# A change to a kernel

A Trainium2 kernel in raw Bass. Each change is traced through the code before it is run; then its result is given, and at the end why.

## The inputs

From the reference program:

~~~python
kernel_name = 'mk_conv_preact_d4_conv_nchw128_4a3cc7'
~~~

The reference program's inputs, by name, type and shape:

~~~text
x: float32 [8, 128, 64, 64]
L0_conv_conv_w: float32 [64, 64, 3, 3]
L0_conv_conv_b: float32 [64]
L0_conv_expand_w: float32 [64, 128]
L0_conv_concat_w: float32 [128, 64]
L0_conv_concat_b: float32 [64]
L0_conv_ln_g: float32 [64]
L0_conv_ln_b: float32 [64]
L0_conv_in_w: float32 [64, 256]
L0_conv_in_b: float32 [256]
L0_conv_conv1d_w: float32 [3, 128]
L0_conv_conv1d_b: float32 [128]
L0_conv_xproj_w: float32 [128, 36]
L0_conv_dt_w: float32 [4, 128]
L0_conv_dt_b: float32 [128]
L0_conv_A_log: float32 [128, 16]
L0_conv_D_ssm: float32 [128]
L0_conv_out_w: float32 [128, 64]
L0_conv_out_b: float32 [64]
L1_conv_w_down: float32 [128, 128, 9]
L1_conv_w_up: float32 [128, 128, 9]
L1_conv_w_right: float32 [128, 128, 9]
L1_conv_w_left: float32 [128, 128, 9]
L2_conv_w1: float32 [128, 128, 5, 1]
L2_conv_w3: float32 [128, 1, 3, 1]
L2_conv_w4: float32 [128, 3, 1, 8]
L3_conv_offset_w: float32 [27, 128, 3, 3]
L3_conv_offset_b: float32 [27]
L3_conv_dcn_w: float32 [128, 128, 3, 3]
L3_conv_dcn_b: float32 [128]
L3_conv_gamma: float32 [128]
L3_conv_beta: float32 [128]
~~~

## The kernel

This version passes the check below. Parts that the changes do not touch are left out, as marked.

~~~python
from contextlib import ExitStack
import concourse.bass as bass
import numpy as np
from concourse import mybir
F32 = mybir.dt.float32
F32R = mybir.dt.float32r
U32 = mybir.dt.uint32
ALU = mybir.AluOpType
ACT = mybir.ActivationFunctionType
AX_X = mybir.AxisListType.X
P = 128
B, H, W = 8, 64, 64
HW = H * W
CH = 512
NCH = HW // CH
ROWS = CH // W
HALF = 64
NS = 16
PADH, PADW = 3, 2
HP, WP = H + 2 * PADH, W + 2 * PADW
TAPS = 9
K1, K3, GT = 5, 3, 3
K7 = K1 + K3 - 1
CREDIT = 32
def after(eng, sem, k, lag=0):
    eng.wait_ge(sem, k + (1 + CREDIT - lag))
# ... lines 27 to 47 left out
def group_norm_scales(nc, ctx_outer, G, summed=False):
    with ExitStack() as ctx:
        tag = G.tag
        mv = ctx.enter_context(nc.sbuf_tensor(f"gn_mv{tag}", [P, B, 2], F32))
        moments = ctx.enter_context(nc.sbuf_tensor(f"gn_moments{tag}", [P, 2, B], F32))
        mean = ctx.enter_context(nc.sbuf_tensor(f"gn_mean{tag}", [P, 2, B], F32))
        var = ctx.enter_context(nc.sbuf_tensor(f"gn_var{tag}", [P, B], F32))
        ps = ctx.enter_context(nc.psum_tensor(f"gn_ps{tag}", [P, 2, B], F32))
# ... lines 56 to 58 left out
        with nc.Block() as block:
            @block.vector
            def _(dve):
                if summed:
                    for half in (4, 2, 1):
# ... lines 64 to 66 left out
                        nc.vector.tensor_tensor(x[:, :, 0:half], x[:, :, 0:half], x[:, :, half:2 * half], ALU.add).then_inc(s_step, 1)
# ... lines 68 to 70 left out
                else:
# ... lines 72 to 74 left out
                    nc.vector.tensor_copy(moments[:, 0, :], mv[:, :, 0]).then_inc(s_step, 1)
                    nc.vector.tensor_tensor(var[:], mv[:, :, 0], mv[:, :, 0], ALU.mult).then_inc(s_step, 1)
                    dve.wait_ge(s_step, S + B + 2)
                    nc.vector.tensor_tensor(moments[:, 1, :], mv[:, :, 1], var[:], ALU.add).then_inc(s_step, 1)
                dve.wait_ge(s_ps, done + 1)
                nc.vector.tensor_copy(mean[:], ps[:]).then_inc(s_step, 1)
# ... lines 81 to 85 left out
                nc.vector.reciprocal(G.rstd[:], mv[:, :, 0]).then_inc(s_step, 1)
                dve.wait_ge(s_step, S + B + 7)
                nc.vector.scalar_tensor_tensor(G.shift[:], mean[:, 0, :], -1.0, G.rstd[:], ALU.mult, ALU.mult).then_inc(s_step, 1)
                dve.wait_ge(s_step, S + B + 8)
            @block.tensor
            def _(pe):
                pe.wait_ge(s_step, S + B + 3)
                nc.tensor.matmul(ps[:].rearrange("p a b -> p (a b)"), G.group_mean, moments[:].rearrange("p a b -> p (a b)"),
                                 start=True, stop=True).then_inc(s_ps, 1)
            @block.scalar
            def _(act):
                act.wait_ge(s_step, S + B + 6)
# ... lines 98 to 106 stand in the diff
        def sem(name):
            return ctx.enter_context(nc.semaphore(name))
        weights2 = Layer2Weights(nc, G, outer, ctx)
# ... lines 110 to 120 stand in the diff
        s_raw, s_whi, s_wlo = sem("p_raw_landed"), sem("p_w_hi"), sem("p_w_lo")
        s_conv = [sem(f"p_conv{s}") for s in range(NG)]
        s_half = [sem(f"p_half_copied{s}") for s in range(NG)]
        s_sum = [sem(f"p_sum{s}") for s in range(NG)]
        s_new = [sem(f"p_new{s}") for s in range(NG)]
# ... lines 126 to 154 stand in the diff
                clear = G.ring[0:W + 1, HW // (4 * P):, :]
                pool.memset(clear.rearrange("p r e -> p (r e)"), 0.0).then_inc(s_zero, 1)
                weights2.make(pool)
                pool.wait_ge(s_zero, 1)
                flat_clear = clear.rearrange("p r e -> p (r e)")
                second = G.table[1, 0:(W + 1) * (W + 1), :].rearrange("(y x) e -> y (x e)", x=W + 1)
# ... lines 161 to 164 left out
            def _(act):
                def split(d):
                    if d >= 2:
                        for s in range(NG):
                            act.wait_ge(s_conv[s], LINES * (d - 1))
# ... lines 170 to 196 stand in the diff
                                normalise(s, t + 1, 1)
                                copy_half(0, t, s)
                    for s in range(NG):
                        copy_half(0, LINES, s)
                first_sweep()
                for d in range(1, 4):
                    for s in range(NG):
                        act.wait_ge(s_new[s], LINES * d)
                        act.wait_ge(s_lo[s], H * d)
                        round_line(d, 0, s)
                    if d + 1 < 4:
                        split(d + 1)
# ... lines 209 to 214 stand in the diff
                    pe.wait_ge(s_wlo, d + 1)
# ... lines 216 to 229 stand in the diff
            def _(dve):
                def rest_of_line(d, t, s):
                    dve.wait_ge(s_hi[s], t + (1 + H * d))
                    dve.tensor_tensor(lo[s], line(d, s, t), hi[s].bitcast(F32),
                                      ALU.subtract).then_inc(s_lo[s], 1)
                def add_first_x1(t):
                    dve.wait_ge(s_lo[0], t + (1 + H * 3))
                    x = line(3, 0, t)[:, 0, :]
                    dve.tensor_tensor(x, x, first_x1[:, :, t * -1 + (H - 1)], ALU.add).then_inc(s_added, 1)
                for d in range(4):
                    for s in range(NG):
                        rest_of_line(d, 0, s)
                    if d == 3:
                        dve.wait_ge(G.first_x1_landed, 16)
                    with dve.Fori(1, H) as t:
                        for s in range(NG):
# ... lines 246 to 252 stand in the diff
                            dve.scalar_tensor_tensor(line(d, s, t), inflow, 0.0, line(d, s, t), ALU.max,
                                                     ALU.add).then_inc(s_new[s], 1)
                            dve.wait_ge(s_new[s], t + LINES * d)
# ... lines 256 to 258 left out
                for s in range(NG):
                    dve.wait_ge(s_lo[s], 4 * H)
                add_first_x1(H - 1)
                dve.wait_ge(s_added, H)
class Layer2Weights:
    def __init__(self, nc, G, outer, ctx):
        def sb(where, name, shape):
            return where.enter_context(nc.sbuf_tensor(name, shape, F32))
        self.G = G
        G.w7, G.edge, G.w4 = sb(outer, "l2_w7", [P, K7, P]), sb(outer, "l2_edge", [P, 4, P]), sb(outer, "l2_w4", [P, GT, P])
        self.w1, self.w3 = sb(ctx, "l2_w1", [P, K1, P]), sb(ctx, "l2_w3", [P, K3, P])
        self.w4g, self.tmp = sb(ctx, "l2_w4g", [P, GT, 8]), sb(ctx, "l2_tmp", [P, P])
        self.landed = ctx.enter_context(nc.semaphore("c_weights_landed"))
        self.made = ctx.enter_context(nc.semaphore("c_weights_made"))
# ... lines 273 to 301 left out
def load_images_and_weights(nc, G, T, x_dram, clear):
    with ExitStack() as ctx:
        def sb(name, shape, dt=F32):
            return ctx.enter_context(nc.sbuf_tensor(name, shape, dt))
# ... lines 306 to 315 left out
        ps = ctx.enter_context(nc.psum_tensor("w_ps", [P, 8, P], F32))
        s_zero, s_ld, s_mm, s_v, s_hw, s_st = [ctx.enter_context(nc.semaphore(f"w0_{n}"))
                                               for n in ("zero", "landed", "products", "made", "halves_landed", "stats")]
        s_exp = ctx.enter_context(nc.semaphore("w0_exponential"))
        concat_b, ln_g, ln_b, out_b, d_ssm = (cols[:, k:k + 1] for k in range(5))
        c1w = cols[:, 5:8]
        with nc.Block() as block:
            @block.gpsimd
            def _(pool):
# ... lines 325 to 334 left out
            def _(sp):
                sp.dma_start(G.small[:], G.d["small"]).then_inc(s_ld, 16)
                for b in range(4):
                    sp.dma_start(G.X[:, b, :], x_dram[b]).then_inc(G.x_landed[b], 16)
# ... lines 339 to 358 left out
            def _(pe):
# ... lines 360 to 370 left out
            def _(act):
# ... lines 372 to 374 left out
            def _(dve):
# ... lines 376 to 414 left out
        with nc.Block() as block:
            @block.sync
            def _(sp):
# ... lines 418 to 421 left out
def layer0(nc, G, x_dram, x1_dram, c_dram):
# ... lines 423 to 426 left out
    KEEP = G.KEEP
    with ExitStack() as ctx:
        def sb(name, shape, dt=F32):
            return ctx.enter_context(nc.sbuf_tensor(name, shape, dt))
# ... lines 431 to 469 left out
        pf = [ctx.enter_context(nc.psum_tensor(f"m_pf{i}", [P, CH], F32)) for i in range(2)]
# ... lines 471 to 477 left out
        def sem(name):
            q = ctx.enter_context(nc.semaphore("m_" + name))
            credited.append(q)
            return q
        s.p1, s.sq, s.var, s.lnv, s.rstd, s.u = (sem(n) for n in ("p1", "sq", "var", "lnv", "rstd", "u"))
# ... lines 483 to 485 left out
        s.dterm, s.y, s.out, s.fin, s.add = (sem(n) for n in ("dterm", "y", "out", "fin", "add"))
        s.B, s.dA, s.U, s.S, s.HC, s.sum = (sem(n) for n in ("B", "dA", "U", "S", "HC", "sum"))
# ... lines 488 to 508 left out
        def front_pe(g, b, c, what):
# ... lines 510 to 518 left out
            if what in ("tap 0", "tap 1", "tap 2"):
# ... lines 520 to 525 left out
                mm = pe.matmul(pf[0][:], T.scan_in[rows, j, :], un[rows, par, j:j + CH], start=(j == 0), stop=(j == 2))
# ... lines 527 to 539 left out
        def front_act(g, b, c, what):
            act, par = nc.scalar, c % 2
            if what == "norm":
# ... lines 543 to 545 left out
                def tokens(part, first, last):
                    return act.activation(xnc[part, c % 4, first:last], xa[part, par, first:last], ACT.Identity,
                                          bias=G.shift[part, bass.ds(b, 1)], scale=G.rstd[part, bass.ds(b, 1)])
# ... lines 549 to 559 left out
            if what == "pad":
# ... lines 561 to 563 left out
                def rows(part, first, last):
                    return act.activation(xn[part, par, first:last, 1:1 + W], xb[part, par, first:last, :], ACT.Identity,
                                          bias=T.shift_hw[part, bass.ds(b, 1)], scale=T.scale_hw[part, bass.ds(b, 1)])
# ... lines 567 to 651 left out
        def program(eng, at, chunk, front, finish, before=lambda: None):
            def parts(n, one_ahead, two_ahead):
# ... lines 654 to 674 left out
        with nc.Block() as block:
            @block.sync
            def _(sp):
# ... lines 678 to 685 left out
                def x_hw(g, b, c):
                    after(sp, s.xn, g, 2)
                    top, bottom = int(c == 0), int(c == NCH - 1)
                    first, last = c * ROWS - 1 + top, (c + 1) * ROWS + 1 - bottom
# ... lines 690 to 768 left out
            def _(pe):
                def sum_state(g, n):
# ... lines 771 to 773 left out
                    pe.matmul(pY[:], G.ident, hc[:, n % NHC, :], start=False, stop=(n == NS - 1),
                              skip_group_check=True).then_inc(s.sum, 1)
# ... lines 776 to 817 left out
            def _(act):
# ... lines 819 to 862 left out
            def _(pool):
# ... lines 864 to 870 left out
                def result(g):
# ... lines 872 to 874 left out
                    pool.tensor_tensor(res[:, c % 2, :], res[:, c % 2, :], fin[:], ALU.add).then_inc(s.add, 1)
# ... lines 876 to 886 left out
            def _(dve):
# ... lines 888 to 891 left out
                def chunk(g, b, c, prev, parts_ahead):
# ... lines 893 to 899 left out
                    for n in range(NS):
# ... lines 901 to 907 left out
                        dve.tensor_tensor_scan(h[:, n, :], dA[:, n % NDA, :], pB[:, n % NB, :],
                                               T.zero[:, 0:1] if c == 0 else h[:, n, CH - 1:CH],
                                               ALU.mult, ALU.add).then_inc(s.S, 1)
# ... lines 911 to 916 left out
def layers2_and_3(nc, G, x1_dram, x3_dram, out):
    E = W + 1
    NT = CH // P
    NG = TAPS * NT
# ... lines 921 to 924 left out
    GN = 11
    NM = 13
    NO = 3 * TAPS
    QUAD, QUADS = 32, P // 32
    NCLEAR = -(-E * 2 * P // ((RING - HW // (4 * P)) * 4 * P))
    SPAN = 2 * P
    ROUNDS = E * E // SPAN + 1
    TILES = 4
# ... lines 933 to 936 left out
    L_PE, L_ROWS, L_GATE, L_UPDATE = {}, {}, {}, {}
# ... lines 938 to 943 left out
    NORM_AT = max(L_UPDATE)
    T_AT = NORM_AT + 6
    STEPS = ((0, 5), (5, 9), (9, NM))
    T_TABLE = {T_AT + 2 * m: m for m in range(ROUNDS)}
    T_TILE = {at + 1: m for at, m in T_TABLE.items()}
    FIRST_CHUNK_AT = T_AT + 6 + len(STEPS)
    T_PE, T_ROWS, T_OFFS, T_TURN, T_MASK, T_INDEX = {}, {}, {}, {}, {}, {}
    for i in range(NCH):
        at = T_AT + NT * i
        for j in range(TAPS):
            T_PE.setdefault(at + (0, 2, 3)[j // QUADS], []).append((i, j))
        T_ROWS[at - 1] = i
        T_OFFS[at + 4] = i
        T_TURN[at + 5] = i
        T_MASK[at + 6] = i
        for n, steps in enumerate(STEPS):
            T_INDEX[at + 6 + n] = (i, steps)
    ALL = NCH * TAPS
    NORM_STEPS = ((0, (0, 5)), (2, (5, 9)), (3, (9, GN)))
# ... lines 963 to 968 stand in the diff
            return ctx.enter_context(nc.sbuf_tensor(name, shape, dt))
        def sem(name):
            return ctx.enter_context(nc.semaphore(name))
        table = G.table
        base = sb("d_base", [P, 2, NCH, NG])
# ... lines 974 to 979 left out
        with ExitStack() as ctx2:
            def sb2(name, shape, dt=F32):
                return ctx2.enter_context(nc.sbuf_tensor(name, shape, dt))
            def bank(name, shape):
                return ctx2.enter_context(nc.psum_tensor(name, shape, F32))
            xn2 = sb2("l2_xn", [P, 2, ROWS + 2 * PADH, WP])
# ... lines 986 to 989 left out
            mom, gm = sb2("d_moments", [P, 2]), sb2("d_group_moments", [P, 2])
            t3 = sb2("d_gn_tmp", [P, 2])
            norms = sb2("d_norms", [P, 2, 2])
            x1 = gate
            xn = sb2("d_xn", [P, 2, (ROWS + 3) * E + 2])
            om_s = sb2("d_om", [P, CH])
            tT = sb2("d_tT", [P, 2, 4 * P])
            mask = sb2("d_mask", [P, NG])
            V, F, T1 = (sb2(f"d_{n}", [P, 2, NG]) for n in ("V", "F", "T1"))
            I = sb2("d_I", [P, 2, NG], mybir.dt.int32)
            WT = sb2("d_WT", [P, 2, 2, NG])
            J = sb2("d_J", [P, NG])
            tb = sb2("d_table_base", [P, 1])
            IDX = sb2("d_idx", [P, NCH, NG], U32)
            W4 = sb2("d_w4", [P, NCH, NG * 4])
            idx_now = sb2("d_idx_now", [P, 2, NG], U32)
# ... lines 1006 to 1015 stand in the diff
            ps_out = bank("d_ps_out", [P, CH])
            s_offs = sem("d_offsets_out")
            s_omT = sem("d_offsets_turned")
# ... lines 1019 to 1021 left out
            s_math = sem("d_index_steps")
# ... lines 1023 to 1030 left out
            s_gn, s_gm, s_sd = sem("d_gn_steps"), sem("d_gn_moments"), sem("d_gn_deviation")
            s_xn, s_conv, s_mask = sem("d_xn_ready"), sem("d_offsets_summed"), sem("d_mask")
            credited = (s_offs, s_omT, s_tabT, s_tT, s_math, s_mix, s_turn, s_samp, s_dcn, s_out, s_xn2, s_t4, s_gate,
                        s_t3, s_prod, s_x, s_st2, s_add, s_st1, s_gn, s_gm, s_sd, s_xn, s_conv, s_mask)
# ... lines 1035 to 1040 left out
            def table_bank(s, m):
                return ps_b if s.sampling or m % 2 == 0 else ps_s[0]
            s_wnow, s_inow, s_r0, s_st = sem("d_w_now"), sem("d_idx_now"), sem("d_corner0"), sem("d_stats")
# ... lines 1044 to 1053 stand in the diff
                    self.adding = preparing and adding
                    self.q = p + 1
                def ahead(self, at, n):
                    if self.preparing and n in at:
                        return self.q, at[n]
                    if self.sampling and n + ALL in at:
                        return self.p, at[n + ALL]
# ... lines 1061 to 1069 left out
            with nc.Block() as block:
                @block.sync
                def _(sp):
                    def load_x1(q, i):
# ... lines 1074 to 1076 left out
                        sp.dma_start(x1[:], x1_dram[:, bass.ds(CH * gA, CH)]).then_inc(s_x1, 16)
                    for s in credited:
                        sp.sem_inc(s, CREDIT)
                    sp.sem_inc(s_add, NCH)
                    for dst, n in ((base[:].rearrange("p a c k -> p (a c k)"), "base"), (off_w[:], "off_w"),
# ... lines 1082 to 1087 stand in the diff
                        sp.dma_start(table[a, E * E:E * E + 1, :], xn[0:1, 0, 0:2 * P]).then_inc(s_border, 16)
                    sp.wait_ge(s_const, 16 * 7)
                    def image(s):
# ... lines 1091 to 1096 stand in the diff
                                     x3_dram[bass.ds(q, 1)].rearrange("o p f -> p (o f)"),
                                     G.X[:, q, :]).then_inc(s_x3, 16)
                        if s.adding:
                            load_x1(q + 1, 0)
                        flat = table[q % 2]
# ... lines 1102 to 1107 stand in the diff
                                sp.dma_start(flat[SPAN * m:SPAN * (m + 1), :].rearrange("(p s) e -> p (s e)", s=2),
                                             table_tile(s, m)).then_inc(s_tab[m % TILES], 16)
                            else:
# ... lines 1111 to 1119 left out
                def _(pool):
# ... lines 1121 to 1148 left out
                def _(act):
                    act.wait_ge(s_zero, 4)
                    def rows(dst, ready, p, c, above, below, side, scale, bias):
# ... lines 1152 to 1156 left out
                        lo = above if top else 0
# ... lines 1158 to 1160 left out
                        act.activation(dst[:, lo:lo + n, side:side + W], XV[:, p, first:first + n, :],
                                       ACT.Identity, bias=bias, scale=scale).then_inc(ready, 1)
# ... lines 1163 to 1167 left out
                    def keep_output(gG):
                        act.wait_ge(s_dcn, TAPS * gG + (TAPS + CREDIT))
                        apart(act, s_passed_act)
                        act.activation(XF[:, bass.ds(CH * gG, CH)], ps_out[:], ACT.Identity,
                                       bias=vecs[:, 0:1]).then_inc(s_out, 1)
                    def sample(s, c, k):
# ... lines 1174 to 1180 left out
                        for t in range(NT):
                            m = NT * k + t
                            r0 = act.activation(R[:, k % 3, t, :], ring[:, m % RING, 0:P], ACT.Copy,
                                                scale=w_now[:, c % 2, 4 * m:4 * m + 1])
# ... lines 1185 to 1191 left out
                    def deviation(q, which):
                        after(act, s_gn, GN * (2 * q + which) + 8)
                        act.activation(t3[:, 1:2], t3[:, 0:1], ACT.Sqrt, bias=G.eps5[:, 0:1]).then_inc(s_sd, 1)
                    def prepare(s, n):
# ... lines 1196 to 1223 left out
                        if s.preparing and n in T_TILE:
                            q, m = s.q, T_TILE[n]
                            after(act, s_tabT, ROUNDS * q + m)
                            before = m - (2 if s.sampling else TILES)
# ... lines 1228 to 1236 left out
                        if s.ahead(T_MASK, n):
# ... lines 1238 to 1240 left out
                            act.wait_ge(s_math, NM * gT + CREDIT)
# ... lines 1242 to 1256 left out
                def _(pe):
                    def contract(gG, k):
                        pe.wait_ge(s_samp, TAPS * gG + (k + 1 + CREDIT))
                        if k == 0:
                            pe.wait_ge(s_out, gG + CREDIT)
                        pe.matmul(ps_out[:], dcn_w[:, k, :], samp[:, k % 3, :], start=(k == 0),
                                  stop=(k == TAPS - 1)).then_inc(s_dcn, 1)
                    def gate_tap(q, i, k):
# ... lines 1265 to 1270 left out
                        mm = pe.matmul(ps_b[:].rearrange("p t (h w) -> p (t h) w", w=W), w4[:, k, :],
                                       xn2[:, i % 2, PADH:PADH + ROWS, 2 * k:2 * k + W], start=(k == 0), stop=(k == GT - 1))
                        if k == GT - 1:
                            mm.then_inc(s_t4, 1)
                    def column_tap(q, i, j):
# ... lines 1276 to 1288 left out
                        mm = pe.matmul(o3, w7[:, j, :], xn2[:, i % 2, j:j + ROWS, PADW:PADW + W],
                                       start=(j == 0), stop=(j == K7 - 1), skip_group_check=True)
                        if j == K7 - 1:
                            mm.then_inc(s_t3, 1)
                    def turn_table(s, q, m):
# ... lines 1294 to 1300 left out
                        for later in range(2):
                            for dy in range(2):
                                first = SPAN * m - E * (ROWS * i - 1) + E * dy + later
                                turned = pe.transpose(table_bank(s, m)[:, 2 * later + dy, :],
                                                      xn[:, i % 2, first:first + each * (P - 1) + 1:each], G.ident)
                        turned.then_inc(s_tabT, 1)
                    def offset_tap(q, i, tap):
# ... lines 1308 to 1314 left out
                        at = E * (1 + ki) + kj
                        quad = tap % QUADS
                        mm = pe.matmul(ps_a[QUAD * quad:QUAD * (quad + 1), :], off_w[:, tap, :],
                                       xn[:, i % 2, at:at + ROWS * E].rearrange("p (h w) -> p h w", w=E)[:, :, 0:W],
                                       start=(tap < QUADS), stop=(tap + QUADS >= TAPS))
                        if tap == TAPS - 1:
                            mm.then_inc(s_conv, 1)
                    def sample(s, c, k):
                        gG = NCH * s.p + c
                        pe.wait_ge(s_samp, TAPS * gG + (k - 3 + 1 + CREDIT))
                        after(pe, s_mix, TAPS * gG + k)
                        for t in range(NT):
                            turned = pe.transpose(ps_s[k % 3][:, t, :], R[:, k % 3, t, :], G.ident)
                        turned.then_inc(s_turn, 1)
                        if k >= BEHIND:
# ... lines 1330 to 1335 stand in the diff
                    def prepare(s, n):
                        if s.preparing:
                            for i, j in L_PE.get(n, ()):
# ... lines 1339 to 1341 left out
                                    column_tap(s.q, i, j - GT)
                            if n == NORM_AT + 1:
                                group_moments(s.q, 1)
# ... lines 1345 to 1350 stand in the diff
                            if n in T_TABLE:
                                turn_table(s, s.q, T_TABLE[n])
                            for i, tap in T_PE.get(n, ()):
                                offset_tap(s.q, i, tap)
                        if s.ahead(T_TURN, n):
                            q, i = s.ahead(T_TURN, n)
# ... lines 1357 to 1362 stand in the diff
                            turned.then_inc(s_omT, 1)
                    def image(s):
                        for n in range(ALL):
# ... lines 1366 to 1371 stand in the diff
                            contract(B * NCH - 1, k)
                    passes(pe, image, end=end)
                @block.vector
                def _(dve):
                    def update(q, i):
# ... lines 1377 to 1383 left out
                        apart(dve, s_passed_dve)
                        x = G.X[:, q, CH * i:CH * (i + 1)]
                        dve.tensor_tensor(x, x, gate[:], ALU.add).then_inc(s_x, 1)
# ... lines 1387 to 1394 stand in the diff
                            apart(dve, s_passed_dve)
                            dve.tensor_tensor(x, x, x1[:], ALU.add).then_inc(s_add, 1)
                        after(dve, s_add, gA)
                        apart(dve, s_passed_dve)
                        dve.bn_stats(SF[:, gA, :], x).then_inc(s_st1, 1)
                    def image_norm(q, which, first, last):
                        step_0, norm = GN * (2 * q + which), norms[:, which, :]
                        def do(step, make, alone=False):
                            if not first <= step < last:
                                return
                            after(dve, s_gn, step_0 + step, 1)
                            if alone:
                                apart(dve, s_passed_dve)
                            make().then_inc(s_gn, 1)
# ... lines 1409 to 1425 left out
                    def next_table(s):
                        dve.wait_ge(s_math, NM * NCH * s.q + CREDIT)
                        dve.tensor_scalar(tb[:], tb[:], -1.0, float(E * E + 1), ALU.mult, ALU.add).then_inc(s_tb, 1)
                        dve.wait_ge(s_tb, s.q)
                        apart(dve, s_passed_dve)
                    def indices(q, i, first, last):
                        gT = NCH * q + i
                        def do(step, make):
                            if not first <= step < last:
                                return
                            dve.wait_ge(s_math, NM * gT + (step + CREDIT))
                            make().then_inc(s_math, 1)
# ... lines 1438 to 1459 left out
                    def next_chunk(p, c):
                        gG = NCH * p + c
                        dve.wait_ge(s_math, NM * gG + (NM + CREDIT))
                        dve.tensor_copy(idx_now[:, c % 2, :], IDX[:, c, :]).then_inc(s_inow, 1)
                        dve.tensor_copy(w_now[:, c % 2, :], W4[:, c, :]).then_inc(s_wnow, 1)
                    def statistics(gG):
                        dve.wait_ge(s_out, gG + (1 + CREDIT))
# ... lines 1467 to 1493 left out
                    def prepare(s, n):
                        if s.preparing:
# ... lines 1496 to 1499 left out
                            for later, steps in NORM_STEPS:
                                if n == NORM_AT + later:
                                    image_norm(s.q, 1, *steps)
                                if s.adding and n == FIRST_NORM_AT + later:
# ... lines 1504 to 1512 left out
                        if not s.sampling and n == FIRST_CHUNK_AT:
                            next_chunk(0, 0)
                    def image(s):
# ... lines 1516 to 1521 stand in the diff
                            dve.sem_inc(s_acc, -NG * NCH)
                    for i in range(NCH):
                        add_x1(0, i)
                    for _, steps in NORM_STEPS:
# ... lines 1526 to 1528 left out
        HB = HW // 2
        mv = sb("b_mv", [P, 2])
        std = sb("b_std", [P, 1])
        scale, shift = sb("b_scale", [P, 1]), sb("b_shift", [P, 1])
# ... lines 1533 to 1537 left out
        with nc.Block() as block:
            @block.vector
            def _(dve):
                dve.bn_aggr(mv[:], G.stats[:].rearrange("p b c s -> p (b c s)")).then_inc(s_step, 1)
                dve.wait_ge(s_std, 1)
                dve.reciprocal(scale[:], std[:]).then_inc(s_step, 1)
                dve.wait_ge(s_step, 2)
                dve.tensor_tensor(scale[:], scale[:], vecs[:, 1:2], ALU.mult).then_inc(s_step, 1)
                dve.wait_ge(s_step, 3)
                dve.tensor_tensor(mv[:, 1:2], mv[:, 0:1], scale[:], ALU.mult).then_inc(s_step, 1)
                dve.wait_ge(s_step, 4)
                dve.tensor_tensor(shift[:], vecs[:, 2:3], mv[:, 1:2], ALU.subtract).then_inc(s_step, 1)
                for n in range(2 * B):
# ... lines 1551 to 1556 left out
                    dve.tensor_tensor(x, x, x3[:, n % 4, :], ALU.add).then_inc(s_sum, 1)
            @block.scalar
            def _(act):
                act.wait_ge(s_step, 1)
                act.activation(std[:], mv[:, 1:2], ACT.Sqrt, bias=G.eps5[:, 0:1]).then_inc(s_std, 1)
                act.wait_ge(s_step, 5)
                for n in range(2 * B):
# ... lines 1564 to 1566 left out
                    act.activation(z[:, n % 2, :], G.X[:, b, h * HB:(h + 1) * HB], ACT.Identity,
                                   bias=shift[:, 0:1], scale=scale[:, 0:1]).then_inc(s_z, 1)
            @block.gpsimd
            def _(pool):
# ... lines 1571 to 1576 left out
            def _(sp):
                for n in range(2 * B):
                    b, h = n // 2, n % 2
                    sp.wait_ge(s_sum, n + 1)
                    sp.dma_start(out[b][:, h * HB:(h + 1) * HB], G.X[:, b, h * HB:(h + 1) * HB]).then_inc(s_stored, 16)
                sp.wait_ge(s_stored, 16 * 2 * B)
def build_program(nc, d, out):
    class G:
        pass
    G.d = d
# ... lines 1587 to 1589 left out
    with ExitStack() as ctx:
        def sb(name, shape, dt=F32):
            return ctx.enter_context(nc.sbuf_tensor(name, shape, dt))
        G.X = sb("X", [P, B, HW])
        G.stats = sb("stats", [P, B, NCH, 6])
        G.sums = sb("sums", [P, B, 2, NCH])
        G.small = sb("small", [P, 4 * P + 32])
        G.ident = G.small[:, 0:P]
        G.group_mean = G.small[:, P:2 * P]
        G.mean64 = G.small[:, 2 * P:3 * P]
        G.centre = G.small[:, 3 * P:4 * P]
        G.pick = G.small[:, 4 * P:4 * P + 32]
        G.eps5 = sb("eps5", [P, 1])
        G.rstd = sb("rstd", [P, B])
        G.shift = sb("shift", [P, B])
        G.gn_sems = [ctx.enter_context(nc.semaphore(n)) for n in ("gn_step", "gn_group_moments", "gn_std")]
        G.gn_done = 0
        G.KEEP, G.NI, G.RING = 2, 4, 12
        G.x_landed = [ctx.enter_context(nc.semaphore(f"x_landed{b}")) for b in range(B)]
        for n, stage in (("L0", lambda: layer0(nc, G, d["x"], x1, c_rows)), ("L1", lambda: layer1(nc, G, ctx, x1)),
                         ("L2", lambda: layers2_and_3(nc, G, x1, x3, out))):
            G.tag = n
            if n == "L1":
                G.ring = sb("d_ring", [P, G.RING, 4 * P])
                G.first_x1_landed = ctx.enter_context(nc.semaphore("first_x1_landed"))
# ... lines 1615 to 1669 left out
~~~

## The check

Each version is built for the chip and then run in the instruction-level simulator with its race detector on. The run must end, and the outputs must be finite and agree with the reference within bounds. A version can fail by a data race, a semaphore race, a deadlock, NaN or inf, wrong values, a read of memory that it has not written, or a refusal by the build. The simulator fills memory that was never written with NaN and refuses most reads of bytes that still belong to an earlier tile.

## Change 1, to the kernel above

~~~diff
--- before.py
+++ after.py
@@ -98,9 +98,11 @@
                 nc.scalar.activation(mv[:, :, 0], mean[:, 1, :], ACT.Sqrt, bias=G.eps5[:, 0:1]).then_inc(s_std, 1)
 def layer1(nc, G, outer, x1_dram):
     NG, NI, LINES = 2, G.NI, H - 1
+    FIRST, COUNT = (0, NI), (NI, B - 1 - NI)
     HALFWAY = H // 2
     MID = TAPS // 2
     INSIDE = [(k, max(0, MID - k), W - max(0, k - MID)) for k in (MID, *range(MID), *range(MID + 1, TAPS))]
+    PAD, REACH = (0, MID), (INSIDE, [(k, 0, W) for k, _, _ in INSIDE])
     with ExitStack() as ctx:
         def sb(name, shape, dt=F32):
             return ctx.enter_context(nc.sbuf_tensor(name, shape, dt))
@@ -110,11 +112,10 @@
         raw = sb("prop_raw", [P, TAPS * P])
         w_hi = sb("prop_w_hi", [P, 2, TAPS * P], F32R)
         w_lo = sb("prop_w_lo", [P, 2, TAPS * P], F32R)
-        parts = [sb(f"prop_parts{s}", [P, 2, W, NI], F32R) for s in range(NG)]
-        hi = [t[:, 0, :, :].rearrange("p w i -> p i w") for t in parts]
-        lo = [t[:, 1, :, :].rearrange("p w i -> p i w") for t in parts]
-        ps = [ctx.enter_context(nc.psum_tensor(f"prop_ps{s}", [P, 2, W, NI], F32)) for s in range(NG)]
-        sums = [sb(f"prop_sum{s}", [P, W, NI]) for s in range(NG)]
+        parts = [sb(f"prop_parts{s}", [P, 2, W + 2 * PAD[s], COUNT[s]], F32R) for s in range(NG)]
+        hi, lo = ([t[:, h, PAD[s]:PAD[s] + W, :].rearrange("p w i -> p i w") for s, t in enumerate(parts)] for h in range(2))
+        ps = [ctx.enter_context(nc.psum_tensor(f"prop_ps{s}", [P, 2, W, COUNT[s]], F32)) for s in range(NG)]
+        sums = [sb(f"prop_sum{s}", [P, W, COUNT[s]]) for s in range(NG)]
         s_zero = sem("p_zero")
         s_late = sem("p_second_halves_landed")
         s_norm = [sem(f"p_S_normed{s}") for s in range(NG)]
@@ -126,29 +127,32 @@
         s_hi = [sem(f"p_hi{s}") for s in range(NG)]
         s_lo = [sem(f"p_lo{s}") for s in range(NG)]
         s_added = sem("p_first_x1_added")
+        s_last, s_pad = sem("p_last_image_normed"), sem("p_pads_zeroed")
         XV = G.X[:].rearrange("p b (h w) -> p b h w", h=H)
         first_x1 = G.ring[:, 0:HW // (4 * P), :].rearrange("p r e -> p (r e)").rearrange("p (h w) -> p h w", h=H)
         names = ["w_down", "w_up", "w_right", "w_left"]
         def line(d, s, t):
             idx = t if d % 2 == 0 else t * -1 + (H - 1)
             if d < 2:
-                return XV[:, NI * s:NI * s + NI, idx, :]
-            return XV[:, NI * s:NI * s + NI, :, idx]
+                return XV[:, FIRST[s]:FIRST[s] + COUNT[s], idx, :]
+            return XV[:, FIRST[s]:FIRST[s] + COUNT[s], :, idx]
         with nc.Block() as block:
             @block.sync
             def _(sp):
                 sp.dma_start(raw[:], G.d[names[0]]).then_inc(s_raw, 16)
-                for b in range(NI, B):
+                for b in range(NI, B - 1):
                     sp.dma_start(G.X[:, b, 0:HALFWAY * W], x1_dram[:, b * HW:b * HW + HALFWAY * W]).then_inc(G.x_landed[b], 16)
-                for b in range(G.KEEP, B):
+                for b in range(G.KEEP, B - 1):
                     sp.dma_start(G.X[:, b, HALFWAY * W:HW], x1_dram[:, b * HW + HALFWAY * W:(b + 1) * HW]).then_inc(s_late, 16)
                 weights2.load(sp)
+                sp.dma_start(G.X[:, B - 1, :], x1_dram[:, (B - 1) * HW:B * HW]).then_inc(G.x_landed[B - 1], 16)
                 sp.dma_start(first_x1[:].rearrange("p h w -> p (h w)"), x1_dram[:, 0:HW]).then_inc(G.first_x1_landed, 16)
                 for d in range(1, 4):
                     sp.wait_ge(s_wlo, d)
                     sp.dma_start(raw[:], G.d[names[d]]).then_inc(s_raw, 16)
             @block.gpsimd
             def _(pool):
+                pool.memset(parts[1][:].bitcast(F32).rearrange("p a w i -> p (a w i)"), 0.0).then_inc(s_pad, 1)
                 for d in range(4):
                     pool.wait_ge(s_whi, d + 1)
                     pool.tensor_tensor(w_lo[:, d % 2, :], raw[:], w_hi[:, d % 2, :].bitcast(F32), ALU.subtract).then_inc(s_wlo, 1)
@@ -170,27 +174,29 @@
                     act.wait_ge(s_raw, 16 * (d + 1))
                     act.activation(w_hi[:, d % 2, :], raw[:], ACT.Copy).then_inc(s_whi, 1)
                 def round_line(d, t, s):
+                    if d == 0 and s == 1:
+                        act.wait_ge(s_pad, 1)
                     act.activation(hi[s], line(d, s, t), ACT.Copy).then_inc(s_hi[s], 1)
                 def copy_half(d, t, s):
                     act.wait_ge(s_conv[s], t + LINES * d)
                     act.activation(sums[s][:], ps[s][:, 1, :, :], ACT.Copy).then_inc(s_half[s], 1)
                 def normalise(s, first, n):
-                    for b in range(NI * s, NI * s + NI):
+                    for b in range(FIRST[s], FIRST[s] + COUNT[s]):
                         x = XV[:, b, bass.ds(first, n), :].rearrange("p h w -> p (h w)")
                         act.activation(x, x, ACT.Identity, bias=G.shift[:, b:b + 1],
                                        scale=G.rstd[:, b:b + 1]).then_inc(s_norm[s], 1)
                 def first_sweep():
                     for s in range(NG):
-                        for b in range(NI * s, NI * s + NI):
+                        for b in range(FIRST[s], FIRST[s] + COUNT[s]):
                             act.wait_ge(G.x_landed[b], 32)
                         normalise(s, 0, 2)
-                        act.wait_ge(s_norm[s], NI)
+                        act.wait_ge(s_norm[s], COUNT[s])
                         round_line(0, 0, s)
                         if s == 0:
                             split(0)
                     for first, last in ((1, HALFWAY - 1), (HALFWAY - 1, LINES)):
                         if first > 1:
-                            act.wait_ge(s_late, 16 * (B - G.KEEP))
+                            act.wait_ge(s_late, 16 * (B - 1 - G.KEEP))
                             split(1)
                         with act.Fori(first, last) as t:
                             for s in range(NG):
@@ -209,6 +215,11 @@
                     with act.Fori(1, H) as t:
                         for s in range(NG):
                             copy_half(d, t, s)
+                act.wait_ge(G.x_landed[B - 1], 32)
+                last = G.X[:, B - 1, :]
+                act.activation(last, last, ACT.Identity, bias=G.shift[:, B - 1:B],
+                               scale=G.rstd[:, B - 1:B]).then_inc(s_last, 1)
+                act.wait_ge(s_last, 1)
             @block.tensor
             def _(pe):
                 for d in range(4):
@@ -216,14 +227,16 @@
                     with pe.Fori(1, H) as t:
                         for s in range(NG):
                             pe.wait_ge(s_hi[s], t + H * d)
-                            for k, a, b in INSIDE:
+                            for k, a, b in REACH[s]:
+                                first = PAD[s] + a + k - MID
                                 pe.matmul(ps[s][:, 1, a:b, :], w_lo[:, d % 2, k * P:(k + 1) * P],
-                                          parts[s][:, 0, a + k - MID:b + k - MID, :],
+                                          parts[s][:, 0, first:first + b - a, :],
                                           start=(k == MID), stop=False, skip_group_check=True)
                             pe.wait_ge(s_lo[s], t + H * d)
-                            for k, a, b in INSIDE:
+                            for k, a, b in REACH[s]:
+                                first = PAD[s] + a + k - MID
                                 mm = pe.matmul(ps[s][:, :, a:b, :], w_hi[:, d % 2, k * P:(k + 1) * P],
-                                               parts[s][:, :, a + k - MID:b + k - MID, :],
+                                               parts[s][:, :, first:first + b - a, :],
                                                start=False, stop=(k == TAPS - 1), skip_group_check=True)
                             mm.then_inc(s_conv[s], 1)
             @block.vector
@@ -246,7 +259,7 @@
                             dve.wait_ge(s_half[s], t + LINES * d)
                             dve.tensor_tensor(sums[s][:], ps[s][:, 0, :, :], sums[s][:], ALU.add).then_inc(s_sum[s], 1)
                             if d == 0:
-                                dve.wait_ge(s_norm[s], t * NI)
+                                dve.wait_ge(s_norm[s], t * COUNT[s])
                             dve.wait_ge(s_sum[s], t + LINES * d)
                             inflow = sums[s][:].rearrange("p w i -> p i w")
                             dve.scalar_tensor_tensor(hi[s], inflow, 0.0, line(d, s, t), ALU.max, ALU.add).then_inc(s_hi[s], 1)
@@ -963,6 +976,27 @@
     ADD_AT = {T_AT + NT * i: i for i in range(NCH)}
     X1_LOAD = {max(0, NT * i - 4) // 2: i for i in range(1, NCH)}
     FIRST_NORM_AT = max(T_MASK)
+    LINES, MID = H - 1, TAPS // 2
+    INSIDE = [(k, max(0, MID - k), W - max(0, k - MID)) for k in (MID, *range(MID), *range(MID + 1, TAPS))]
+    LINE_AT, LINES_BEFORE, WEIGHTS_AT = {}, {}, {}
+    d, t, free, before = 0, 1, 0, -1
+    for p in range(B - 2):
+        for n in range(ALL):
+            LINES_BEFORE[p, n] = LINES * d + t - 1
+            at = ALL * p + n
+            if d == 4 or at < free or n in T_TURN or n == FIRST_NORM_AT + 1 or (n <= NORM_AT and n % 2):
+                continue
+            since = [k for k in range(before + 1, at + 1)]
+            turned = [k for k in since if k % ALL in T_MASK]
+            LINE_AT[p, n] = (d, t, NCH * (turned[-1] // ALL + 1) + T_MASK[turned[-1] % ALL] if turned else None,
+                             p + 2 if any(k == ALL * p + FIRST_NORM_AT + 2 for k in since) else None)
+            before, t = at, t + 1
+            if t > LINES:
+                d, t = d + 1, 1
+                m = max(0, (n + 1 - T_AT) // 2 + 1)
+                WEIGHTS_AT[(p, m) if m < ROUNDS else (p + 1, -1)] = d
+                free = max(at, ALL * p + NORM_AT + 1 if m == 0 else 0) + 4
+    assert d == 4 and before < ALL * (B - 3) + T_AT
     assert max(ADD_AT) < FIRST_NORM_AT and max(FIRST_NORM_AT + 3, max(T_TABLE) + 3, max(T_INDEX)) < ALL
     with ExitStack() as ctx:
         def sb(name, shape, dt=F32):
@@ -1006,10 +1040,12 @@
             w_now = sb2("d_w_now", [P, 2, NG * 4])
             R = sb2("d_mix", [P, 3, NT, P])
             samp = sb2("d_samp", [P, 3, CH])
+            w_line = sb2("p_w_line", [P, TAPS * P])
             ps_a = bank("l_ps_a", [P, CH])
             ps_b = bank("l_ps_b", [P, NT, P])
             ps_c = bank("l_ps_c", [P, CH])
             ps_moments = (ps_c[:, 0:2], ps_a[:, 0:2])
+            ps_line = ps_c[:, CH // 2:CH // 2 + W]
             ps_om = ps_c[:, 0:NT * NO].rearrange("p (t o) -> p t o", o=NO)
             acc = bank("d_acc", [P, NT, P])
             ps_s = [bank(f"d_ps_s{i}", [P, NT, P]) for i in range(3)]
@@ -1044,10 +1080,14 @@
             s_passed, s_passed_dve, s_passed_act = (sem(f"d_waits_passed{n}") for n in ("", "_dve", "_act"))
             s_land = [sem(f"d_tap_landed{i}") for i in range(DEEP)]
             s_tb = sem("d_table_base_set")
+            s_wline, s_line_conv, s_line = sem("p_line_weights_landed"), sem("p_line_summed"), sem("p_line_updated")
             XV = G.X[:].rearrange("p b (h w) -> p b h w", h=H)
             XF = G.X[:].rearrange("p b f -> p (b f)")
             SF = G.stats[:].rearrange("p b c s -> p (b c) s")
             SI = G.stats[:].rearrange("p b c s -> p b (c s)")
+            def line(d, t):
+                idx = t if d % 2 == 0 else H - 1 - t
+                return XV[:, B - 1, idx, :] if d < 2 else XV[:, B - 1, :, idx]
             class Pass:
                 def __init__(self, p, sampling=True, preparing=True, first=False, adding=True):
                     self.p, self.sampling, self.preparing, self.first = p, sampling, preparing, first
@@ -1082,6 +1122,12 @@
                                    (off_b[:], "off_b"), (dcn_w[:], "dcn_w"), (vecs[:, 0:1], "dcn_b"),
                                    (vecs[:, 1:2], "gamma"), (vecs[:, 2:3], "beta")):
                         sp.dma_start(dst, G.d[n]).then_inc(s_const, 16)
+                    line_weights = ["w_down", "w_up", "w_right", "w_left"]
+                    sp.dma_start(w_line[:], G.d[line_weights[0]]).then_inc(s_wline, 16)
+                    def load_line_weights(d):
+                        if d < 4:
+                            sp.wait_ge(s_line_conv, LINES * d)
+                            sp.dma_start(w_line[:], G.d[line_weights[d]]).then_inc(s_wline, 16)
                     sp.wait_ge(s_zero, 4)
                     sp.wait_ge(G.table_cleared, 16 * NCLEAR)
                     for a in range(2):
@@ -1091,6 +1137,7 @@
                         if not s.preparing:
                             return
                         q = s.q
+                        load_line_weights(WEIGHTS_AT.get((s.p, -1), 4))
                         after(sp, s_x, NCH * q + (NCH - 1))
                         apart(sp, s_passed)
                         sp.dma_start(x3_dram[q] if isinstance(q, int) else
@@ -1102,6 +1149,7 @@
                         for m in range(ROUNDS):
                             if s.adding and m in X1_LOAD:
                                 load_x1(q + 1, X1_LOAD[m])
+                            load_line_weights(WEIGHTS_AT.get((s.p, m), 4))
                             after(sp, s_tT, ROUNDS * q + m)
                             apart(sp, s_passed)
                             if m < ROUNDS - 1:
@@ -1330,6 +1378,23 @@
                             contract(gG, k - BEHIND)
                         elif not (s.first and c == 0):
                             contract(gG - 1, k - BEHIND + TAPS)
+                    def sum_line(d, t, turned, moments):
+                        if t == 1:
+                            pe.wait_ge(s_wline, 16 * (d + 1))
+                        if LINES * d + t > 1:
+                            pe.wait_ge(s_line, LINES * d + t - 1)
+                        if turned is not None:
+                            pe.wait_ge(s_math, NM * turned + (1 + CREDIT))
+                        if moments is not None:
+                            after(pe, s_gn, GN * 2 * moments + 5)
+                        x = line(d, t - 1)
+                        for k, a, b in INSIDE:
+                            mm = pe.matmul(ps_line[:, a:b], w_line[:, k * P:(k + 1) * P], x[:, a + k - MID:b + k - MID],
+                                           start=(k == MID), stop=(k == TAPS - 1), skip_group_check=True)
+                        mm.then_inc(s_line_conv, 1)
+                    def lines_read(p, n):
+                        if LINES_BEFORE.get((p, n), 0):
+                            pe.wait_ge(s_line, LINES_BEFORE[p, n])
                     def group_moments(q, which):
                         after(pe, s_gn, GN * (2 * q + which) + 4)
                         pe.matmul(ps_moments[which], G.group_mean, mom[:], start=True, stop=True).then_inc(s_gm, 1)
@@ -1345,6 +1410,7 @@
                             if s.adding and n == FIRST_NORM_AT + 1:
                                 after(pe, s_mask, NCH * s.q + (NCH - 1))
                                 pe.wait_ge(s_math, NM * NCH * s.q + (NM * (NCH - 1) + 1 + CREDIT))
+                                lines_read(s.p, n)
                                 group_moments(s.q + 1, 0)
                             if n == T_AT and not s.sampling:
                                 pe.wait_ge(s_const, 16 * 7)
@@ -1357,6 +1423,7 @@
                             gT = NCH * q + i
                             after(pe, s_offs, gT)
                             pe.wait_ge(s_math, NM * gT + CREDIT)
+                            lines_read(s.p, n)
                             for t in range(NT):
                                 turned = pe.matmul(ps_om[:, t, :], om_s[:, t * P:(t + 1) * P], off_w[:, TAPS, 0:NO],
                                                    start=True, stop=True)
@@ -1366,6 +1433,8 @@
                             if s.sampling:
                                 sample(s, n // TAPS, n % TAPS)
                             prepare(s, n)
+                            if (s.p, n) in LINE_AT:
+                                sum_line(*LINE_AT[s.p, n])
                     group_moments(0, 0)
                     def end():
                         for k in range(TAPS - BEHIND, TAPS):
@@ -1387,8 +1456,14 @@
                         after(dve, s_x, gL)
                         apart(dve, s_passed_dve)
                         dve.bn_stats(SF[:, gL, :], x).then_inc(s_st2, 1)
+                    def update_line(d, t, *_):
+                        dve.wait_ge(s_line_conv, LINES * d + t)
+                        x = line(d, t)
+                        dve.scalar_tensor_tensor(x, ps_line, 0.0, x, ALU.max, ALU.add).then_inc(s_line, 1)
                     def add_x1(q, i):
                         gA = NCH * q + i
+                        if q == B - 1:
+                            dve.wait_ge(s_line, 4 * LINES)
                         x = XF[:, bass.ds(CH * gA, CH)]
                         if not (isinstance(q, int) and q == 0):
                             dve.wait_ge(s_x1, 16 * gA + (16 - 16 * NCH))
@@ -1516,6 +1591,10 @@
                         for n in range(ALL):
                             if s.sampling:
                                 sample(s, n // TAPS, n % TAPS)
+                            if (s.p, n - 1) in LINE_AT:
+                                update_line(*LINE_AT[s.p, n - 1])
+                            elif n == 0 and (s.p - 1, ALL - 1) in LINE_AT:
+                                update_line(*LINE_AT[s.p - 1, ALL - 1])
                             prepare(s, n)
                         if s.sampling:
                             dve.wait_ge(s_acc, NG * NCH)
~~~

### Trace

Step 1. Hunks in order.
- layer1 constants: FIRST=(0,4), COUNT=(4,3), PAD=(0,4), REACH. Image 7 leaves the sweep.
- `parts`, `hi`, `lo`, `ps`, `sums` are sized by COUNT; `parts[1]` gets pads.
- s_last and s_pad are new. `line`, loads, s_late and the pool memset change.
- ACT: s_pad wait, COUNT loops, and image 7 normalised at the end. PE: REACH. DVE: s_norm factor.
- layers2_and_3: tables LINE_AT, LINES_BEFORE, WEIGHTS_AT; `w_line`; `ps_line` in bank ps_c; s_wline, s_line_conv, s_line.
- SP weight loads; PE `sum_line` and `lines_read`; DVE `update_line` and a wait in `add_x1`.

Step 2. Shapes in layer1. `ps[0]` is 2*64*4*4 = 2048 bytes and `ps[1]` is 1536; each fits a bank. `parts[1]` is [P,2,72,3]. For s=1, `first = 4 + 0 + k - 4 = k`, so k=0 reads 0..63 and k=8 reads 8..71, inside 72. For s=0, `first = a + k - 4` equals the old index. Tap MID covers 0:64 and starts, so every column is opened before the others add. The generator unpacks into two lists, h=0 and h=1.

Step 3. Who writes the pads? `pool.memset(parts[1]...)` zeroes all 432 elements. Can it land after the first real write? ACT waits `s_pad, 1` before `round_line(0, 0, 1)`. DVE writes lo[1] after s_hi[1], and PE reads after s_hi[1]. Later writes touch only 4..67. The pads stay zero, so the added edge products add nothing.

Step 4. Counts in layer1. s_late: b=2..6 is 5 DMAs, 80, and the wait is 16*(8-1-2)=80. s_norm[1]: `normalise(s,0,2)` gives 3 and each trip 3 more. DVE at t=1 waits 3 (lines 0 and 1 ready) and at t=63 waits 189, given after 62 further trips: 3+186. Images 0 to 6 still see x_landed 32, with the earlier 16 given in layer0.

Step 5. Image 7. One DMA adds 16, and ACT waits 32 before normalising in place, then waits s_last. No line in layer1 touches image 7 before that, since `line` covers 0..3 and 4..6. The block ends after this wait, so the next phase finds normalised bytes.

Step 6. Does the table build, or does `assert d == 4` stop it? The later assert demands FIRST_NORM_AT+3 = T_AT+37 < 72, so T_AT ≤ 34 and NORM_AT ≤ 28. At the extreme, a pass has 15 even slots up to 28, then 43, less 8 turns and 1 moments slot: 49. d=0 ends at pass 1, n=26; m is 0, so free is n=33. d=1 ends at pass 2, n=49, free 53. d=2 ends at pass 3, n=71; weights go to key (4,-1), free is pass 4 n=3. Pass 4 gives 47, pass 5 gives 16, ending at n=29, below 34. This case builds, and a smaller NORM_AT leaves at least as many slots.

Step 7. Recurrence. `sum_line(d,t)` reads line t-1 after s_line ≥ 63d+t-1; update (d,t) waits s_line_conv ≥ 63d+t. For d=0,t=1 there is no wait and the line is the normalised one. For d=1,t=1 the wait is 63, all of the down sweep. For d=3,t=63 the waits are 251 and 252. Line indices follow the old ones, row for d<2 and column otherwise, with reversal on odd d. DVE rereading its own earlier line is ordered through PE's wait on s_line. The value is x += max(sum,0) as before, with float32 products in place of split ones.

Step 8. Bank ps_c. ps_line covers columns 256..319; ps_om covers 0..107; moments use 0..1. Could `start=True` break an open group? The ps_om matmuls are each start and stop, and so are the moments. The column taps accumulate into `o3`, whose bank is in left out lines. No `lines_read` guards them, so the change presumes another bank; the printed lines do not settle it.

Step 9. PE against readers of ps_c. The Trainium skill's PSUM page says a bank and quadrant may not be touched by two engines at once, whatever the columns. T_TURN is excluded from line slots; T_TURN and the moments call `lines_read`, whose count includes line n-1. DVE issues that update in slot n, before its prepare. A line at T_MASK waits s_math ≥ NM*gT+1+CREDIT, which is index step 0 done. Does that also cover ACT's mask read? The moments code waits both s_mask and s_math, while `sum_line` waits only s_math. If step 0 waits for the mask, the one wait suffices. Of s_math, ACT waits only NM*gT+CREDIT ahead of the mask, so the two readers of one bank are kept apart if DVE waits for s_mask. That line is left out, so this is a residual risk.

Step 10. Moments. The slot FIRST_NORM_AT+1 is skipped, and the next line waits `after(pe, s_gn, GN*2*(p+2)+5)`: step 5, the copy out, issued by DVE at FIRST_NORM_AT+2. DVE needs no line from that slot first, so no cycle. At p=0,n=0 no such wait exists after pass -1, but PE's `sample` waits s_mix for that slot; if DVE raises it, that follows all of pass -1 on DVE, whose steps wait on one another. The line raising s_mix is not printed.

Step 11. DVE's update against ACT's mask read. No line sits in T_TURN, so no update falls in slot T_MASK. The update from T_TURN-1 is awaited by PE before it writes ps_om. Those reads are apart.

Step 12. Weights. The first load gives 16; load d waits s_line_conv ≥ 63d, so PE has finished reading `w_line`; PE waits 16(d+1) at t=1. Can SP be stuck behind a later PE slot? For d=2 in the extreme case, the end is n=49 and m=9; the preceding wait is for tile 8, turned at T_AT+16=50, stored by ACT at 51; the next line is at 53. With m=0, SP first waits the last s_x, at NORM_AT, and the line comes no earlier than NORM_AT+5. No cycle shows.

Step 13. `add_x1(7, i)` runs in pass 5 from T_AT, after 252 lines are issued, so wait 252 can be met. The keys need Python integers for p; `isinstance(q, int)` hints that a register was once possible, and a runtime loop in `passes` would leave wait 252 unmet. `passes` is left out. `w_line` adds 4608 bytes, with the total not formable.

Step 14. Weighing. The riskiest access is the line matmul into ps_c beside the offset and mask reads; `pe.wait_ge(s_math, NM * turned + (1 + CREDIT))` closes it for DVE, and for ACT if step 0 follows the mask. Hidden column banks, `passes` and space remain. Nothing printed fails, so the forecast is that it passes, with a race on ps_c as the next likeliest.

Verdict before the run: it passes the check (chance of passing: 72 in 100).

### Result

The version deadlocked.

~~~text
DeadlockException: Deadlock detected!
simulate(): machine quiescent with 7 timeline(s) still parked — deadlock:
  Core 0: PE waits for SP, SP waits for DVE, DVE waits for PE.
  The program has branches, so an instruction said to be still to come may never run.
  Core 0: PE is stuck at I-43845 (EventSemaphore, just before kernel.py:1392): p_line_weights_landed (Sem243) is 16 and must be >= 32. SP I-25930 (DMACopy, kernel.py:1130) would add 16, but comes 2 instructions after I-25927, where SP is stuck; 2 more instructions would add to it.
  Core 0: SP is stuck at I-25927 (EventSemaphore, just before kernel.py:1117): c_x1_added (Sem222) is 56 and must be >= 57. DVE I-54705 (TensorTensor, kernel.py:1471) would add 1, but comes 2 instructions after I-54702, where DVE is stuck; 39 more instructions would add to it.
  Core 0: DVE is stuck at I-54702 (TensorScalarPtr, kernel.py:1462): p_line_summed (Sem244) is 63 and must be >= 64. PE I-43854 (Matmult, kernel.py:1392) would add 1, but comes 9 instructions after I-43845, where PE is stuck; 188 more instructions would add to it.
  Core 0: ACT is stuck at I-36081 (Activation, kernel.py:1278): d_table_turned (Sem202) is 66 and must be >= 67. PE I-43869 (Matmult, kernel.py:1352) would add 1, but comes 20 instructions after I-43845, where PE is stuck; 101 more instructions would add to it.
  ... the rest is left out
~~~

## Trying a fix

PE lacks the second line weights (16 of 32). SP's weight load stands behind its wait for `c_x1_added` 57. That count starts at 32 + 8, so 57 is the first add of image 3, in pass 1 at slot `T_AT`. With `X1_LOAD[0]` = 1, SP likely waits in `load_x1(3, 1)` for it. DVE reaches that add only after `update_line`, which needs `p_line_summed` 64 from PE. When m is 0, `free` may be `NORM_AT + 5`, that is `T_AT - 1`; its update precedes the add in slot `T_AT`. The new call placed below `load_x1` closes the cycle. For positive m the add lies at most at n + 3, before the next line. A repair must issue the weights before that wait; exchanging the calls keeps the tables and slots unchanged.

~~~diff
--- before.py
+++ after.py
@@ -1148,7 +1148,7 @@
                         flat = table[q % 2]
                         for m in range(ROUNDS):
+                            load_line_weights(WEIGHTS_AT.get((s.p, m), 4))
                             if s.adding and m in X1_LOAD:
                                 load_x1(q + 1, X1_LOAD[m])
-                            load_line_weights(WEIGHTS_AT.get((s.p, m), 4))
                             after(sp, s_tT, ROUNDS * q + m)
                             apart(sp, s_passed)
~~~

Within its round, SP now waits only for the finished direction's sums before issuing the weights. Those sums come from a slot no later than `T_AT + 2 * m - 2`, while the delayed x1 chunk is first needed at `T_AT + 2 * m + 4`, so the exchange adds no cycle. No count or space total changes. The main risk is a fault hidden by the deadlock, such as the bank `ps_c` beside the mask read, where `sum_line` waits only for `s_math`. Passing remains likelier. Chance of passing: 77 in 100.

The patched version passed the check.

The run confirms that the exchange removes the deadlock and that no second fault stood behind it; the patched version was not run on a chip. It cures the fault: the weights no longer queue behind an add that needs them. In a round with both loads, the x1 prefetch now waits for the finished direction's sums, which gives up a little freedom. The waits inside `load_x1` are left out, so the cause reads them from the message. That a repair must issue the weights before that wait was too strong: by the printed order, putting the next line's update behind the add in slot `T_AT` would break this cycle too (not run).

## Why change 1 failed

The deciding rule comes from the code and the message: each in-order stream is stopped at a wait whose increment stands behind another stream's wait. Before the change this cycle could not form, because no add that SP waited for depended on a DMA queued behind that same wait. The Trainium skill's page on debugging hangs lists unsatisfiable semaphore waits as a cause of hangs, so a chip would be expected to hang too (not run).

The trace in hindsight. Step 12 went wrong. It asked whether SP could be stuck behind a later PE slot, and for m=0 said "SP first waits the last s_x, at NORM_AT, and the line comes no earlier than NORM_AT+5. No cycle shows." It passed over `if s.adding and m in X1_LOAD:`, printed directly above the weight load.

Step 6 had already computed the fatal slot for its extreme case: m is 0 and `free` is 33 with `T_AT` 34. Setting `X1_LOAD`, `ADD_AT` and the order in DVE's `image`, update before prepare, beside that number would have shown the cycle, once it is inferred that `load_x1` waits for the add before it, since `x1` is a single buffer; that wait is left out. Step 13 examined `add_x1` only for its wait of 252, not as the event that SP needs.

Step 14's "Nothing printed fails" rested on the same oversight: the order of the two loads on SP is printed, though the wait inside `load_x1` is not. Its leading suspicion, a race on `ps_c`, did not appear in the run of the patched version, which leaves those lines unchanged.

To carry over. When a DMA is added to an existing in-order queue, check every wait that stands before it in that queue, those of earlier iterations included: none may need an event that comes only after work that depends on the new DMA.
